# A change to a kernel

A Trainium2 kernel in raw Bass. Each change is traced through the code before it is run; then its result is given, and at the end why.

## The inputs

From the reference program:

~~~python
kernel_name = 'mk_gnn_resnorm_d4_gnn_r64_90af4f'
~~~

The reference program's inputs, by name, type and shape:

~~~text
x: float32 [50000, 128]
src: int32 [25000]
dst: int32 [25000]
edge_attr_128: float32 [25000, 128]
edge_weight: float32 [25000]
L0_gnn_weight: float32 [128, 128]
L0_gnn_bias: float32 [128]
L1_gnn_W: float32 [5, 128, 128]
L1_gnn_b: float32 [5, 128]
L1_gnn_gamma: float32 [5, 128]
L1_gnn_beta: float32 [5, 128]
L2_gnn_W: float32 [128, 128]
L2_gnn_b: float32 [128]
L2_gnn_We: float32 [128, 128]
L2_gnn_be: float32 [128]
L3_gnn_coeffs_t: float32 [3]
L3_gnn_lin_weight: float32 [3, 128, 128]
L3_gnn_lin_bias: float32 [3, 128]
L3_gnn_att_src: float32 [3, 1, 4, 32]
L3_gnn_att_dst: float32 [3, 1, 4, 32]
~~~

## The kernel

This version passes the check below. Parts that the changes do not touch are left out, as marked.

~~~python
import concourse.bass as bass
from concourse import mybir
from contextlib import ExitStack
F32, BF16, I32, U8 = mybir.dt.float32, mybir.dt.bfloat16, mybir.dt.int32, mybir.dt.uint8
ALU, ACT, AX = mybir.AluOpType, mybir.ActivationFunctionType, mybir.AxisListType
P, D = 128, 128
N, E = 50000, 25000
TE = 125
T = E // TE
GR = 4
U = 2 * GR
IT = T // U
TG = T // 2
NG = 5
RG = NG * GR
# ... lines 16 to 24 left out
NJ = 13
CHUNKS = NC_ // NJ
SLOTS = 3
# ... lines 28 to 31 left out
def build(nc, x0, src, dst, ea, ew, w0, b0, w1, b1, gamma, beta, w2, b2, we, be, coef, linw, linb, asrc, adst, out):
    assert CHUNKS % SLOTS == 0 and T * TE == E and IT * U == T and NI * NB * GR == T and NB % NG == 0 and NB % 2 == 0 and CHUNKS * NJ == NC_ and CHUNKS % 2 == 0
    ctx = ExitStack()
    def sb(name, shape, dt=F32):
        return ctx.enter_context(nc.sbuf_tensor(name, shape, dt))
    phase = []
    def sem(name):
        phase.append(nc.alloc_semaphore(name=name))
        return phase[-1]
    def end_phase():
        with nc.Block() as block:
            @block.gpsimd
            def _(pool):
                nc.clear_and_free_semaphores(phase)
        phase.clear()
    def sems(name, n):
        return [sem(f"{name}{i}") for i in range(n)]
    def pool_sems(name, n):
        return [ctx.enter_context(nc.semaphore(f"{name}{i}")) for i in range(n)]
    def dram(name, shape, dt=F32):
        return nc.dram_tensor(name, shape, dt).ap()
# ... lines 53 to 59 stand in the diff
        x1 = dram("x1", (N, D))
        x2n = dram("x2n", (N, D + 1))
        x3 = dram("x3", (N, D))
        xt_d = dram("xt_d", (N, D + 2 * HEADS))
        ad_d = dram("ad_d", (N, HEADS))
        lastpos = dram("lastpos", (N, 1), I32)
        pair_d = dram("pair_d", (T * P, 2))
        hi_d = dram("hi_d", (TG, P), U8)
        tabs = [dram(f"tab{i}", (POS, D)) for i in range(3)]
        big = sb("big", [P, T * (D + HEADS)])
        keyrow = sb("keyrow", [P, TP * P], U8)
        ident = sb("ident", [P, P])
        iota_f = sb("iota_f", [P, NC_ + 1])
        iota_h = sb("iota_h", [P, NC_ + 2], mybir.dt.float16)
        part_i = sb("part_i", [P, 1], I32)
        part_f = sb("part_f", [P, 1])
        ones = sb("ones", [P, P])
        minus_half = sb("minus_half", [P, NC_ + 1])
# ... lines 78 to 87 left out
        WR = sb("WR", [P, NG, GR * P])
# ... lines 89 to 96 left out
        G = sb("G", [P, RG, D + HEADS])
        Y = sb("Y", [P, RG, D])
# ... lines 99 to 102 left out
        UT = sb("UT", [P, GR, P])
        UO = sb("UO", [P, GR, P])
# ... lines 105 to 116 left out
        col = sb("col", [P, 8])
# ... lines 118 to 130 left out
        tt = sb("tt", [P, NJ])
        cf = sb("cf", [P, NG * P + GR * P])
        rows4 = sb("rows4", [4, 2 * D])
        PS = ctx.enter_context(nc.psum_tensor("PS", [P, 8, 4, P], F32))
        CAR, SUM, PA, PB, PC, ACC1, ACC2 = 0, 1, 3, 5, 7, 6, 7
        def bank(b, n=512):
            return PS[:, b, :, :].rearrange("p a b -> p (a b)")[:, 0:n]
        def steady(eng, *values):
            for v in values:
                if not isinstance(v, int):
                    eng.lower_val(v)
            eng.wait_ge(s_go, 1)
# ... lines 143 to 147 left out
        def link(eng, name, ins):
            s, v = chain[name]
            ins.then_inc(s, 1)
            chain[name] = (s, v + 1)
            eng.wait_ge(s, v + 1)
        s_dve, s_go = (ctx.enter_context(nc.semaphore(n)) for n in ("s_dve", "s_go"))
# ... lines 154 to 162 left out
        W3 = [big[0:TG, 4300 + P * k:4300 + P * k + P].bitcast(BF16).rearrange("p (g i) -> p g i", g=2) for k in range(3)]
        KEEP, VA, VB = [tview(k) for k in range(10, 13)]
        FA, FB = (big[0:TG, 5000 + 256 * k:5256 + 256 * k].rearrange("p (g i) -> p g i", g=2) for k in range(2))
# ... lines 166 to 168 left out
        s_ms, s_ld, s_id, s_tr, s_ky, s_tp, s_zf = (sem(n) for n in ("s_ms", "s_ld", "s_id", "s_tr", "s_ky", "s_tp", "s_zf"))
        s_tl, s_cr, s_cf, s_cs = (sem(n) for n in ("s_tl", "s_cr", "s_cf", "s_cs"))
        with nc.Block() as block:
            @block.sync
            def _(sp):
                sp.wait_ge(s_ms, 3)
                n = 0
                for g in range(2):
                    lo = g * TG * TE
                    for t_, v in ((DI, dst), (SI, src), (WF, ew)):
                        sp.dma_start(t_[:, g, 1:TE + 1],
                                     v[lo:lo + TG * TE].rearrange("(t e) -> t e", e=TE)).then_inc(s_ld, 16)
                        n += 1
                prev = dst[0:E].rearrange("(t e) -> t e", e=TE)
                with nc.allow_non_contiguous_dma(reason="one edge of each tile"):
                    sp.dma_start(DI[1:TG, 0, 0:1], prev[0:TG - 1, TE - 1:TE]).then_inc(s_ld, 16)
                    sp.dma_start(DI[:, 1, 0:1], prev[TG - 1:T - 1, TE - 1:TE]).then_inc(s_ld, 16)
                    sp.dma_start(DI[:, 0, TE + 1:TE + 2], prev[1:TG + 1, 0:1]).then_inc(s_ld, 16)
                    sp.dma_start(DI[0:TG - 1, 1, TE + 1:TE + 2], prev[TG + 1:T, 0:1]).then_inc(s_ld, 16)
                sp.wait_ge(s_ky, 1)
                sp.dma_start(keys_d.rearrange("(g t) i -> t g i", g=2), RT).then_inc(s_tp, 16)
                sp.wait_ge(s_tp, 16)
                flat = keys_d.rearrange("t i -> (t i)")
# ... lines 192 to 198 stand in the diff
                sp.wait_ge(s_cs, 96)
            @block.scalar
            def _(act):
                act.wait_ge(s_zf, 1)
                av = agg[0:TAIL0, :].rearrange("(p n) f -> p n f", n=NC_)
                zv = ZB.rearrange("p (n f) -> p n f", f=D)
                for c in range(CHUNKS):
                    act.dma_start(av[:, c * NJ:(c + 1) * NJ, :], zv).then_inc(s_zf, 16)
                act.dma_start(agg[TAIL0:N, :], ZB[0:TAIL, 0:D]).then_inc(s_zf, 16)
                act.wait_ge(s_zf, 1 + 16 * (CHUNKS + 1))
            @block.gpsimd
            def _(pool):
                pool.iota(iota_i, pattern=[[1, NC_ + 1]], base=0, channel_multiplier=0).then_inc(s_id, 1)
                pool.iota(part_i[:], pattern=[[0, 1]], base=0, channel_multiplier=1).then_inc(s_id, 1)
            @block.vector
            def _(dve):
                nc.vector.memset(ZB, 0.0).then_inc(s_zf, 1)
# ... lines 216 to 239 left out
                for g in range(2):
# ... lines 241 to 243 left out
                    nc.vector.tensor_scalar(PUT[:, g, :], DF[:, g, :], float(N), None, ALU.subtract)
# ... lines 245 to 256 left out
                nc.vector.memset(col[:], 0.0).then_inc(s_ky, 1)
                nc.vector.tensor_scalar(KP8[:, :, 2:TE + 2], endrow[:, :, e], -1.0, 1.0, ALU.mult, ALU.add)
                nc.vector.memset(FA, 0.0)
                nc.vector.memset(FB, 0.0)
# ... lines 261 to 264 left out
                for again in range(2):
                    for k, (f, v) in enumerate(((FA, VA), (FB, VB))):
# ... lines 267 to 273 left out
                    nc.vector.tensor_copy(tails[:, 0, :], FA[:, :, TE])
                    nc.vector.tensor_copy(tails[:, 1, :], FB[:, :, TE])
# ... lines 276 to 287 left out
                for k in range(3):
                    link(dve, "dve", nc.vector.tensor_copy(W3[k], VB))
                    if k < 2:
                        link(dve, "dve", nc.vector.tensor_copy(VA, W3[k]))
                        link(dve, "dve", nc.vector.tensor_tensor(VB, VB, VA, ALU.subtract))
# ... lines 293 to 296 left out
                for k, o in enumerate(outs):
# ... lines 298 to 311 left out
            def _(pe):
                pe.wait_ge(s_ky, 2)
                for k, v in enumerate((KT, WF, SF, DGI, PUT, endrow, SEL)):
# ... lines 315 to 317 left out
                for k in range(3):
                    for g in range(2):
                        ins = nc.tensor.matmul(bank(4 + k)[0:1, TG * g:TG * g + TG], tails[:, k, g:g + 1],
# ... lines 321 to 332 left out
        hi, lo = hip[:, :, 0:T], lop[:, :, 0:T]
# ... lines 334 to 341 left out
        s_w = sem("s_w")
        a_idx, a_lr, a_mask, a_row, a_aggT, a_aggC, a_y, a_yc, a_ch, a_hot, a_hist = (
            sem("a_" + n) for n in "idx lr mask row aggT aggC y yc ch hot hist".split())
# ... lines 345 to 366 left out
        def two_stages(eng, one, two, rest=lambda i, h: None):
            one(0, 0)
            rest(0, 0)
            with eng.Fori(0, IT - 1) as i:
# ... lines 371 to 382 left out
        with nc.Block() as block:
# ... lines 384 to 418 left out
            def _(dve):
# ... lines 420 to 423 left out
                link(dve, "dve", nc.vector.tensor_copy(hi, tmp_i))
                link(dve, "dve", nc.vector.scalar_tensor_tensor(lo, hi, -float(NC_), nod, ALU.mult, ALU.add))
                for op, lim, sg in ((ALU.is_lt, 0.0, 1.0), (ALU.is_ge, float(NC_), -1.0)):
                    link(dve, "dve", nc.vector.tensor_scalar(tmp, lo, lim, sg, op, ALU.mult))
                    link(dve, "dve", nc.vector.tensor_tensor(hi, hi, tmp, ALU.subtract))
                    link(dve, "dve", nc.vector.scalar_tensor_tensor(lo, tmp, float(NC_), lo, ALU.mult, ALU.add))
                link(dve, "dve", nc.vector.tensor_scalar(tail_m, nod, float(TAIL0), None, ALU.is_ge))
                link(dve, "dve", nc.vector.tensor_scalar(nod, nod, float(TAIL0), None, ALU.subtract))
                link(dve, "dve", nc.vector.tensor_tensor(nod, nod, hi, ALU.subtract))
                link(dve, "dve", nc.vector.tensor_tensor(nod, nod, tail_m, ALU.mult))
                link(dve, "dve", nc.vector.tensor_tensor(hi, hi, nod, ALU.add))
# ... lines 435 to 440 left out
                link(dve, "dve", nc.vector.tensor_scalar(edge_p[:, 2:3], edge_p[:, 0:1], 1.0, None, ALU.subtract))
                link(dve, "dve", nc.vector.tensor_scalar(hi, hi, edge_p[:, 0:1], edge_p[:, 2:3], ALU.mult, ALU.add))
# ... lines 443 to 481 left out
                nc.vector.tensor_copy(deg[:, 0, :], bank(ACC1, NCOL))
                nc.vector.tensor_copy(deg[:, 1, :], bank(ACC2, NCOL))
# ... lines 484 to 491 left out
            def _(pe):
                accs = [bank(a, NCOL) for a in (ACC1, ACC2)]
# ... lines 494 to 540 left out
        before = big[:, 2400:2400 + P]
        upto = big[:, 2600:2600 + P]
        s_rows, s_pre, s_lp, s_lps, s_ns = (sem(n) for n in ("s_rows", "s_pre", "s_lp", "s_lps", "s_ns"))
        EMPTY = (TE + 1) * T + T - 1
        with nc.Block() as block:
            @block.vector
            def _(dve):
# ... lines 548 to 550 left out
                nc.vector.tensor_reduce(col[:, 0:1], deg[:, 1, 0:NC_], AX.X, ALU.add)
# ... lines 552 to 554 left out
                link(dve, "dve", nc.vector.tensor_copy(col[:, 1:3], PS[:, 0, 0, 0:2]))
                nc.vector.tensor_scalar(qf, iota_f[:, 0:NCOL], 0.0, 1.0, ALU.mult, ALU.add)
                link(dve, "dve", nc.vector.tensor_copy(cum[:, NC_:NCOL], col[:, 2:3]))
                link(dve, "dve", nc.vector.tensor_tensor_scan(cum[:, 0:NC_], qf[:, 0:NC_], deg[:, 1, 0:NC_],
                                                             col[:, 1:2], ALU.mult, ALU.add))
                link(dve, "dve", nc.vector.tensor_scalar(cum, cum, 1.0, None, ALU.subtract))
# ... lines 561 to 565 left out
                link(dve, "dve", nc.vector.tensor_tensor(qf, qf, has, ALU.subtract))
# ... lines 567 to 586 left out
            def _(pe):
                pe.wait_ge(s_rows, 1)
                nc.tensor.matmul(PS[:, 0, 0, 0:1], before, col[:, 0:1], start=True, stop=True)
                nc.tensor.matmul(PS[:, 0, 0, 1:2], upto, deg[:, 1, NC_:NCOL], start=True, stop=False)
                nc.tensor.matmul(PS[:, 0, 0, 1:2], ones[:], col[:, 0:1], start=False, stop=True).then_inc(s_pre, 1)
# ... lines 592 to 612 left out
        def chunks(eng, slots=2):
            with eng.Fori(0, CHUNKS // slots) as i:
# ... lines 615 to 617 left out
        def areas(widths, at=0, slots=2):
            got = []
            for w in widths:
                got.append([big[:, at + s * NJ * w:at + (s + 1) * NJ * w].rearrange("p (n f) -> p n f", f=w)
                            for s in range(slots)])
                at += slots * NJ * w
            return got
        def one_ahead(eng, one, two):
            one(0, 0, 0)
            with eng.Fori(0, CHUNKS // SLOTS - 1) as i:
# ... lines 628 to 637 left out
        def ln_stats(dve, V, c, s, n, st, per=2):
# ... lines 639 to 641 left out
            ins.then_inc(st[s], 1)
            steady(dve, per * n + 1)
            dve.wait_ge(st[s], per * n + 1)
            for j in range(nj):
                ins = nc.vector.bn_aggr(mv[0:np_, s, j, :], st6[0:np_, j, :])
            ins.then_inc(st[s], 1)
        def ln_scale(pool, c, s, n, st, ps, ready):
            np_, nj = size(c)
            steady(pool, 2 * n + 2)
            pool.wait_ge(st[s], 2 * n + 2)
# ... lines 652 to 668 left out
        def ln_inverse(dve, c, s, n, rooted, fix, ready):
# ... lines 670 to 672 left out
            t = tt[0:np_, 0:nj]
# ... lines 674 to 685 left out
        def norm_pass(tag, loads, V, X, xw, into, make_v, extra_x=None, pe_part=None, prelude=None,
                      pool_part=None, after=None):
            ld, vr, rdy, done, stored, st, xtra, used, ps, rooted, fix = (sems(tag + n, SLOTS) for n in (
                "_ld", "_v", "_rdy", "_x", "_st", "_s", "_xt", "_us", "_ps", "_rt", "_fx"))
            pre = sem(tag + "_pre")
            with nc.Block() as block:
                @block.sync
                def _(sp):
                    if prelude:
                        prelude[0](sp, pre)
                    for c, s, n in chunks(sp, SLOTS):
                        np_, nj = size(c)
                        sp.wait_ge(vr[s], n)
                        for buf, t, w in loads:
                            sp.dma_start(buf[s][0:np_, 0:nj, :], chunk(t, c, w)).then_inc(ld[s], 16)
# ... lines 701 to 704 left out
                def _(dve):
                    if prelude:
                        dve.wait_ge(pre, prelude[1])
                    def to_stats(c, s, n):
                        steady(dve, 16 * len(loads) * (n + 1), n)
                        dve.wait_ge(ld[s], 16 * len(loads) * (n + 1))
# ... lines 711 to 713 left out
                        ln_stats(dve, V[s], c, s, n, st, 3 if pool_part else 2)
                    if pool_part:
                        def with_variance(c, s, n):
                            to_stats(c, s, n)
                            np_, nj = size(c)
                            dve.wait_ge(st[s], 3 * n + 2)
                            nc.vector.tensor_scalar(vv[0:np_, s, 0:nj], mv[0:np_, s, 0:nj, 1], EPS, None,
                                                    ALU.add).then_inc(st[s], 1)
# ... lines 722 to 726 left out
                def _(act):
                    def root(c, s, n):
                        np_, nj = size(c)
                        steady(act, 3 * n + 3, n)
                        act.wait_ge(st[s], 3 * n + 3)
# ... lines 732 to 755 left out
                def _(pool):
                    if pool_part:
                        pool_part(pool)
                    else:
                        for c, s, n in chunks(pool, SLOTS):
                            ln_scale(pool, c, s, n, st, ps, rdy)
# ... lines 762 to 764 left out
        m_sum = sem("m_sum")
# ... lines 766 to 786 left out
        g_got, g_cp = ctx.enter_context(nc.semaphore("g_got")), sem("g_cp")
# ... lines 788 to 802 left out
        l_w, l_wr, l_base, l_m, l_rows, l_keep, l_pad, l_first, l_bz, l_bv, l_wp = (
            sem("l_" + n) for n in "w wr base m rows keep pad first bz bv wp".split())
        l_ft, l_sc, l_bk, l_ev, l_dg, l_he, l_mu, l_lr, l_hl, l_hc, l_z, l_za, l_zc, l_xc, l_mk, l_bn, l_bn2, l_st, l_col, l_pw = (
            sem("l_" + n) for n in "ft sc bk ev dg he mu lr hl hc z za zc xc mk bn bn2 st col pw".split())
        l_tab, l_wc = sems("l_tab", NG), sems("l_wc", NG)
        S = [u[:].rearrange("p s f -> p (s f)") for u in UR]
        QR = cf[:, 0:NG * P].rearrange("p (r f) -> p r f", r=NG)
        BD = cf[:, NG * P:NG * P + GR * P]
# ... lines 811 to 822 left out
        def every_group(eng):
            with eng.Fori(0, NI) as i:
                for q in range(NB):
                    yield i, q
        def lagged(eng, one, two):
            one(0, 0)
            with eng.Fori(0, NI - 1) as i:
# ... lines 830 to 838 left out
        def stores_before(l, k, i, q):
            return 2 * NI * (round_of(l, k) + 1) + NB // NG * i + q // NG
        def is_last(i, q):
            return isinstance(i, int) and i == NI - 1 and q == NB - 1
        def weight_row(c):
            return WR[0:3, c, 0:GR * P // 2].bitcast(BF16)
        def l1_loads(sp, i, q):
            n = NB * i + q
            tile = n * GR
            c = q % NG
            sp.dma_start(weight_row(c), w_d[:, bass.ds(tile * P, GR * P)]).then_inc(l_wc[c], 16)
            sp.dma_start(QR[0:GR, c, :], q_d.rearrange("(t f) -> t f", f=P)[bass.ds(tile, GR), :]).then_inc(l_wc[c], 16)
        def l1_stores(sp, l, k):
            if k == 0:
                for q in range(NG):
                    l1_loads(sp, 0, q)
            def stored(i, q, load):
                sp.wait_ge(l_ev, group_no(l, k, i, q) + 3)
                sp.dma_start(rows_of(tab_out(k), (NB * i + q) * GR), group_of(Y, q % NG)).then_inc(l_tab[q % NG], 16)
                if load:
                    l1_loads(sp, i + (q + NG) // NB, (q + NG) % NB)
# ... lines 860 to 862 left out
            for q in range(NB):
                stored(NI - 1, q, k == 0 and q + NG < NB)
        def l1_gather(pool, l, k):
            stored = 16 * 2 * NI * (round_of(l, k) + 1)
            steady(pool, stored)
            for q in range(NG):
                pool.wait_ge(l_tab[q], stored)
            for t in range(T):
                n = t // GR
                if t % U == 0 and n >= NG - 1:
                    free = round_of(l, k) * GPR + n - NG + 4
# ... lines 874 to 879 left out
        flatY, flatG = Y[:].rearrange("p s f -> p (s f)"), G[:].rearrange("p s f -> p (s f)")
# ... lines 881 to 891 left out
        QF, QI, REST, HAS, GF = (flatG[:, T * k:T * k + T] for k in range(5))
        QI = QI.bitcast(I32)
        LOF = flatG[:, 5 * T:6 * T]
        G2 = flatG[:, 8 * T:9 * T].bitcast(I32)
        SELP = [v.rearrange("p (j k n) -> p j k n", j=2, k=2) for v in (
            flatG[:, 0:4 * T], flatG[:, 4 * T:8 * T], flatY[:, 4 * T:8 * T])]
        GS = flatY[:, 0:2 * T].rearrange("p (t k) -> p t k", k=2)
        WV = flatY[:, 2 * T:4 * T].rearrange("p (k t) -> p k t", k=2)
        rowbuf = cf[0:1]
        tile_keep = rowbuf[:, 0:T]
        run = rowbuf[:, T:3 * T + 2].rearrange("p (k t) -> p k t", k=2)
        AB = UT[0:TG].rearrange("p s f -> p (s f)").rearrange("p (g i k) -> p g i k", g=2, k=2)
        SAD = UO[0:TG].rearrange("p s f -> p (s f)").rearrange("p (k g i) -> p k g i", k=2, g=2)
        KPS, KP = (OT[0:TG].rearrange("p s f -> p (s f)")[:, 2 * P * b:2 * P * b + 2 * P]
                   .rearrange("p (g i) -> p g i", g=2) for b in range(2))
        A5 = KPS
        HI8 = HT[0:TG, 1, 0:P // 4].bitcast(U8)
        tail = HT[0:TG, 2, 0:6].rearrange("p (k g) -> p k g", g=2)
        cin1 = HT[0:TG, 2, 8:12].rearrange("p (k g) -> p k g", g=2)
        C3 = big[:, T * P:T * P + 3 * T].rearrange("p (k t) -> p k t", k=3)
        GP = flatG[:, 0:9 * T].rearrange("p (m k t) -> p m k t", m=3, k=3)
        part12 = HT[:, 3, 0:12]
        all12 = HT[:, 3, 16:28]
        rcols = HT[:, 3, 32:36]
        rr = HT[:, 3, 40:49].rearrange("p (m k) -> p m k", m=3)
# ... lines 917 to 928 stand in the diff
            rows_ab = AB.rearrange("p g i k -> p g (i k)")
            sp.dma_start(table, rows_ab).then_inc(o_st, 16)
            sp.wait_ge(o_h8, 1)
# ... lines 932 to 946 stand in the diff
                sp.wait_ge(o_en, g + 1)
                sp.dma_start(rows_of(tabs[2], GR * g), group_of(Y, g % NG)).then_inc(l_tab[g % NG], 16)
                if g + NG < GPR:
                    sp.wait_ge(l_xc, g + 1)
                    coefficient_rows(g + NG)
        def scalars_pool(pool):
            pool.wait_ge(o_idx, 1)
            for r in range(SR):
                pool.wait_ge(o_st, 16 * (r + 1))
                for t in range(TG, T):
                    pool.indirect_dma_start(GS[:, t, :], None, pair_d, bass.IndirectOffsetOnAxis(
                        ap=G2[:, t:t + 1], axis=0)).then_inc(o_got, 16)
        def scalars_dve(dve):
            e = slice(1, TE + 1)
            dve.wait_ge(o_ld, 32)
            for k in range(2):
                ins = nc.vector.tensor_copy(AB[:, :, :, k], SAD[:, k, :, :])
# ... lines 964 to 970 left out
            link(dve, "dve", nc.vector.tensor_tensor(QF, QF, HAS, ALU.subtract))
            link(dve, "dve", nc.vector.tensor_scalar(HAS, REST, float(T), None, ALU.is_ge))
            link(dve, "dve", nc.vector.tensor_tensor(QF, QF, HAS, ALU.add))
            nc.vector.memset(col[:, 7:8], 0.0).then_inc(o_hi, 1)
# ... lines 975 to 988 left out
            link(dve, "dve", nc.vector.tensor_copy(tile_keep, bank(5)[0:1, 0:T]))
# ... lines 990 to 995 left out
            def picked(r, n):
                dve.wait_ge(o_pg, HALF * r + n + 1)
                b = (HALF * r + n) % 3
                if HALF * r + n >= 3:
                    dve.wait_ge(o_rd, HALF * r + n - 2)
# ... lines 1001 to 1003 left out
            def added(r, n):
                dve.wait_ge(o_tt, HALF * r + n + 1)
                nc.vector.tensor_reduce(GS[:, 2 * n:2 * n + 2, :], SELP[(HALF * r + n) % 3], AX.X, ALU.add).then_inc(o_rd, 1)
            for r in range(SR):
# ... lines 1008 to 1012 left out
                for g in range(2):
# ... lines 1014 to 1016 left out
                    else:
                        link(dve, "dve", nc.vector.memset(col[:, 7:8], 0.0))
# ... lines 1019 to 1022 left out
                for k in range(2):
                    for g in range(2):
                        ins = nc.vector.tensor_tensor_scan(AB[:, g, e, k], KPS[:, g, e], PS[0:TG, 4, 2 * k + g, e],
                                                           0.0, ALU.mult, ALU.add)
                link(dve, "dve", ins)
                nc.vector.tensor_copy(tail[:, 0:2, :], AB[:, :, TE, :].rearrange("p g k -> p k g")).then_inc(o_tl, 1)
                dve.wait_ge(o_cr, 2 * r + 2)
                for k in range(2):
                    ins = nc.vector.tensor_tensor_scan(run[:, k, 1:T + 1], tile_keep, bank(5)[0:1, T * k:T * k + T],
                                                       0.0, ALU.mult, ALU.add)
                ins.then_inc(o_tl, 1)
                dve.wait_ge(o_cr, 2 * r + 3)
                link(dve, "dve", nc.vector.tensor_copy(cin1.rearrange("p k g -> p (k g)"), PS[0:TG, 6, 0, 0:4]))
                for k in range(2):
                    for g in range(2):
                        ins = nc.vector.scalar_tensor_tensor(AB[:, g, e, k], KP[:, g, e], cin1[:, k, g:g + 1],
                                                             AB[:, g, e, k], ALU.mult, ALU.add)
                ins.then_inc(o_ab, 1)
                dve.wait_ge(o_ab, r + 2)
                for k in range(2):
                    nc.vector.tensor_tensor(SAD[:, k, :, e], SAD[:, k, :, e], AB[:, :, e, k], ALU.add)
                if r < SR - 1:
# ... lines 1045 to 1050 stand in the diff
                PS[:, 4:6, :, :].rearrange("p b s c -> p (b s) c")[:, 0:6, 0:TG].rearrange("p (k g) c -> p k g c", g=2),
                EC.unsqueeze(1).to_broadcast([P, 3, 2, TG]), ALU.mult))
            for m in range(3):
                ins = nc.vector.tensor_tensor(GP[:, m, :, :], C3[:, m, :].unsqueeze(1).to_broadcast([P, 3, T]), C3,
                                              ALU.mult)
            link(dve, "dve", ins)
            nc.vector.tensor_reduce(part12[:, 0:3], C3, AX.X, ALU.add)
            nc.vector.tensor_reduce(part12[:, 3:12].rearrange("p (m k) -> p m k", m=3), GP, AX.X, ALU.add)
            nc.vector.memset(col[:, 7:8], 0.0).then_inc(o_sm, 1)
            dve.wait_ge(o_rt, 1)
            nc.vector.tensor_copy(all12, PS[:, 4, 0, 0:12])
            link(dve, "dve", nc.vector.tensor_copy(rcols[:, 0:3], PS[:, 4, 1, 0:3]))
            nc.vector.tensor_tensor(r1s, rcols[:, 0:3], all12[:, 0:3], ALU.mult)
            link(dve, "dve", nc.vector.tensor_tensor(rr, rcols[:, 0:3].unsqueeze(2).to_broadcast([P, 3, 3]),
                                                     rcols[:, 0:3].unsqueeze(1).to_broadcast([P, 3, 3]), ALU.mult))
            link(dve, "dve", nc.vector.tensor_tensor(rr, rr, all12[:, 3:12].rearrange("p (m k) -> p m k", m=3),
                                                     ALU.mult))
            for k in range(2):
                nc.vector.tensor_reduce(s12[:, k:k + 1], r1s, AX.X, ALU.add)
                nc.vector.tensor_reduce(s12[:, 2 + k:3 + k], rr.rearrange("p m k -> p (m k)"), AX.X, ALU.add)
            link(dve, "dve", nc.vector.memset(col[:, 7:8], 0.0))
            nc.vector.tensor_scalar(col[:, 0:1], s12[:, 0:1], 1.0 / N, None, ALU.mult)
            nc.vector.tensor_scalar(col[:, 1:2], s12[:, 2:3], 1.0 / N, None, ALU.mult).then_inc(l_st, 1)
            for g in range(GPR):
                dve.wait_ge(o_ex, g + 1)
                if g >= NG:
                    dve.wait_ge(l_tab[g % NG], 16 * (g // NG))
                nc.vector.tensor_copy(group_of(Y, g % NG), PS[:, 2 + g % 2, :, :]).then_inc(o_en, 1)
        def scalars_pe(pe):
            def to_columns():
                for k in range(2):
                    for g in range(2):
                        ins = nc.tensor.transpose(PS[:, 7, 2 * k + g, 0:TG], AB[:, g, :, k], ident[0:TG, 0:TG])
# ... lines 1084 to 1089 left out
            pe.wait_ge(l_rows, 1)
            for g in range(2):
                ins = nc.tensor.matmul(bank(5)[0:1, TG * g:TG * g + TG], tail[:, 2, g:g + 1], ident[0:TG, 0:TG],
                                       start=True, stop=True)
            ins.then_inc(o_cr, 1)
            for r in range(SR):
# ... lines 1096 to 1109 left out
                for k in range(2):
                    for g in range(2):
                        ins = nc.tensor.matmul(bank(5)[0:1, T * k + TG * g:T * k + TG * g + TG], tail[:, k, g:g + 1],
                                               ident[0:TG, 0:TG], start=True, stop=True)
                ins.then_inc(o_cr, 1)
                pe.wait_ge(o_tl, 2 * r + 3)
                for k in range(2):
                    for g in range(2):
                        ins = nc.tensor.matmul(PS[0:TG, 6, 0, 2 * k + g:2 * k + g + 1],
                                               run[:, k, TG * g:TG * g + TG], ones[0:1, 0:1], start=True, stop=True)
                ins.then_inc(o_cr, 1)
                if r < SR - 1:
                    pe.wait_ge(o_ab, r + 2)
                    to_columns()
            pe.wait_ge(o_co, 1)
            for k, v in enumerate((A5, SAD[:, 0, :, :], SAD[:, 1, :, :])):
                for g in range(2):
                    s = 2 * k + g
                    ins = nc.tensor.transpose(PS[:, 4 + s // 4, s % 4, 0:TG], v[:, g, :], ident[0:TG, 0:TG])
            ins.then_inc(o_c3, 1)
# ... lines 1130 to 1149 stand in the diff
        def scaled_identity(act, l, k, i, q):
            h, g = q % 2, group_no(l, k, i, q)
            steady(act, g + 1)
            act.wait_ge(l_ft, g + 1)
            act.wait_ge(l_sc, g + 1)
            for j in range(GR):
                ins = nc.scalar.activation(M[:, GR * h + j, :], ident[:], ACT.Copy,
                                           scale=wz[:, bass.ds((NB * i + q) * GR + j, 1)])
            ins.then_inc(l_dg, 1)
        def weighted_act(act, l, k):
            for i, q in every_group(act):
                scaled_identity(act, l, k, i, q)
        def turned_act(act, l):
            for i, q in every_group(act):
                h, n, g = q % 2, (l - 1) * GPR + NB * i + q, group_no(l, 0, i, q)
                steady(act, n + 1, g + 3, g + 1)
                act.wait_ge(l_za, n + 1)
                nc.scalar.activation(bank(ZB_[h]), zt_at((NB * i + q) * GR), ACT.Relu,
# ... lines 1168 to 1172 left out
        def kept_act(act, l):
# ... lines 1174 to 1178 left out
            def rows_out(i, q):
# ... lines 1180 to 1182 left out
                act.wait_ge(l_tab[q % NG], before)
                nc.scalar.copy(group_of(Y, q % NG), PS[:, BK_[q % 2], :, :]).then_inc(l_ev, 1)
# ... lines 1185 to 1188 left out
        def l1_pe(pe, l, k):
            def forward(i, q):
# ... lines 1191 to 1194 left out
                for j in range(GR):
                    s = GR * (q % NG) + j
                    pe.wait_ge(l_got[s], 16 * (2 * NI * round_of(l, k) + NB // NG * i + q // NG + 1))
# ... lines 1198 to 1203 left out
                if k == 0:
                    m = (l - 1) * GPR + n
                    pe.wait_ge(l_wc[q % NG], 32 * (NB // NG * NI * (l - 1) + NB // NG * i + q // NG + 1))
                    nc.tensor.matmul(bank(V_[h]), ones_h[:], weight_row(q % NG), start=True, stop=True).then_inc(l_wp, 1)
# ... lines 1208 to 1212 left out
            def backward(i, q):
# ... lines 1214 to 1216 left out
                if k == 0:
                    nc.tensor.matmul(bank(BK_[h]), QR[:, q % NG, :], BD, start=True, stop=False)
# ... lines 1219 to 1226 left out
        def l1_dve(dve, l, k):
            last = k == NL - 1
            def leaky_nodes(i, q):
# ... lines 1230 to 1232 left out
                nc.vector.scalar_tensor_tensor(HTR[q % 2][:].rearrange("p s f -> p (s f)"),
                                               zt_at((NB * i + q) * GR), lk[:, 2:3], bank(ZB_[q % 2]),
                                               ALU.mult, ALU.add).then_inc(l_hl, 1)
            def scanned(i, q):
# ... lines 1237 to 1239 left out
                if k == 0:
                    dve.wait_ge(l_he, n + 1)
                    nc.vector.scalar_tensor_tensor(half, bank(FT_[h]), lk[:, 2:3], half, ALU.mult,
# ... lines 1243 to 1247 left out
                    nc.vector.scalar_tensor_tensor(bank(V_[h]), half, lk[:, 3:4], bank(V_[h]), ALU.add,
# ... lines 1249 to 1259 left out
                nc.vector.tensor_tensor_scan(S[h], keyrow[:, bass.ds(tile * P, GR * P)],
                                             bank(V_[h] if k == 0 else FT_[h]), S[1 - h][:, GR * P - 1:GR * P],
                                             ALU.mult, ALU.add).then_inc(l_sc, 1)
                if last:
                    dve.wait_ge(l_sc, g + 3)
                    mk = HTR[h][:].rearrange("p s f -> p (s f)")
                    nc.vector.scalar_tensor_tensor(mk, keyrow[:, bass.ds(tile * P + 1, GR * P)], 1.0, S[h],
                                                   ALU.subtract, ALU.mult).then_inc(l_mk, 1)
# ... lines 1268 to 1270 left out
            def rows_out(i, q):
# ... lines 1272 to 1275 left out
                dve.wait_ge(l_tab[q % NG], 16 * stores_before(l, k, i, q))
                nc.vector.tensor_tensor(group_of(Y, q % NG), PS[:, BK_[h], :, :],
# ... lines 1278 to 1282 left out
        def totals(dve, l):
            dve.wait_ge(l_bn, GPR * l)
            nc.vector.memset(col[:, 5:6], 0.0)
            nc.vector.bn_aggr(mvL[:], stL[:].rearrange("p a b -> p (a b)")).then_inc(l_bn2, 1)
            dve.wait_ge(l_bn2, 3 * (l - 1) + 1)
            nc.vector.tensor_scalar(col[:, 0:1], mvL[:, 0:1], -float(POS) / N, None, ALU.mult)
            nc.vector.tensor_tensor(col[:, 4:5], mvL[:, 0:1], mvL[:, 0:1], ALU.mult).then_inc(l_bn2, 1)
            dve.wait_ge(l_bn2, 3 * (l - 1) + 2)
            nc.vector.tensor_tensor(col[:, 4:5], col[:, 4:5], mvL[:, 1:2], ALU.add).then_inc(l_bn2, 1)
            dve.wait_ge(l_bn2, 3 * (l - 1) + 3)
            nc.vector.tensor_scalar(col[:, 1:2], col[:, 4:5], float(POS) / N, None, ALU.mult).then_inc(l_st, 1)
        NCOEF = 7
        def inverse_deviation(pool, l):
            steady(pool, NCOEF * (l - 1) + 3)
            pool.wait_ge(l_col, NCOEF * (l - 1) + 3)
            nc.gpsimd.tensor_tensor(col[:, 3:4], col[:, 1:2], minus_half[:, 0:1], ALU.pow).then_inc(l_pw, 1)
        def coefficients(dve, l):
            v = NCOEF * (l - 1)
            dve.wait_ge(l_st, l)
            nc.vector.tensor_tensor(col[:, 2:3], col[:, 0:1], col[:, 0:1], ALU.mult).then_inc(l_col, 1)
            dve.wait_ge(l_col, v + 1)
            nc.vector.tensor_tensor(col[:, 1:2], col[:, 1:2], col[:, 2:3], ALU.subtract).then_inc(l_col, 1)
            dve.wait_ge(l_col, v + 2)
            nc.vector.tensor_scalar(col[:, 1:2], col[:, 1:2], EPS, None, ALU.add).then_inc(l_col, 1)
            dve.wait_ge(l_pw, l)
            nc.vector.tensor_tensor(scol[:], col[:, 3:4], gb[:, 0, bass.ds(l - 1, 1)], ALU.mult).then_inc(l_col, 1)
            dve.wait_ge(l_col, v + 4)
            nc.vector.tensor_tensor(col[:, 2:3], col[:, 0:1], scol[:], ALU.mult).then_inc(l_col, 1)
            dve.wait_ge(l_col, v + 5)
            nc.vector.tensor_tensor(tcol[:], gb[:, 1, bass.ds(l - 1, 1)], col[:, 2:3], ALU.subtract).then_inc(l_col, 1)
# ... lines 1313 to 1318 left out
        def over_layers(eng, program):
            program(0)
            with eng.Fori(1, NL) as l:
                program(l)
        s_gb, l_fin, l_rb = sem("s_gb"), sem("l_fin"), sem("l_rb")
        with nc.Block() as block:
            @block.sync
            def _(sp):
# ... lines 1327 to 1346 left out
                for q in range(NG):
# ... lines 1348 to 1350 left out
            def _(pool):
# ... lines 1352 to 1359 left out
                for q in range(NG):
                    pool.wait_ge(l_tab[q], 16 * 2 * NI * (NL * (NL - 1) + 1))
                pool.wait_ge(l_first, 16)
                pool.indirect_dma_start(G[:, 0, 0:D], None, tabs[2], bass.IndirectOffsetOnAxis(
                    ap=first_i[:, 0:1], axis=0)).then_inc(l_g0, 16)
            @block.vector
            def _(dve):
                dve.wait_ge(s_gb, 32)
                def layer(l):
                    if isinstance(l, int):
                        link(dve, "dve", nc.vector.tensor_scalar(mcol[:], PS[:, ACC1, 0, 0:1], 1.0 / N, None, ALU.mult))
                        nc.vector.tensor_scalar(HT[:, 0, :], ones[:], mcol[:, 0:1], None, ALU.mult).then_inc(l_base, 1)
                        dve.wait_ge(l_w, 32)
                        dve.wait_ge(l_m, 2)
                        nc.vector.tensor_copy(row_a[:], PS[:, PB, 0, :])
                        link(dve, "dve", nc.vector.tensor_copy(row_b[:], PS[:, PB, 1, :]))
                        nc.vector.tensor_scalar(rows4[:, 0:D], row_b[0:4, :], ident[0:4, 0:1], None, ALU.mult)
                        link(dve, "dve", nc.vector.tensor_scalar(rows4[:, D:2 * D], row_a[0:4, :], ident[0:4, 1:2],
                                                                 None, ALU.mult))
                        link(dve, "dve", nc.vector.tensor_tensor(rows4[:, 0:D], rows4[:, 0:D], rows4[:, D:2 * D],
# ... lines 1380 to 1385 stand in the diff
                        link(dve, "dve", nc.vector.memset(cf[:], 0.0))
                        for u in S:
                            link(dve, "dve", nc.vector.memset(u[:, GR * P - 1:GR * P], 0.0))
                        for sm in (l_ft, l_sc, l_bk, l_ev, l_z, l_za, l_zc):
                            credit(sm, 2)
                        credit(l_pad, 1)
                    else:
                        coefficients(dve, l)
                        dve.wait_ge(l_w, 32 * l + 32)
                        nc.vector.tensor_tensor(BD.rearrange("p (s f) -> p s f", f=D), wide(bias, P, GR),
                                                ident[:, 0:GR].unsqueeze(2).to_broadcast([P, GR, D]), ALU.mult)
                        nc.vector.tensor_scalar(HT[:, 0, :], ones[:], lk[:, 3:4], None, ALU.mult)
                        nc.vector.tensor_tensor(wplus[:], wmat[:], ident[:], ALU.add).then_inc(l_wr, 1)
                        dve.wait_ge(l_bz, l)
                        nc.vector.tensor_tensor(bias_z[:], PS[:, BK_[1], 0, :], bias[:], ALU.add).then_inc(l_bv, 1)
                        dve.wait_ge(l_bv, l)
                        for k in range(NL):
                            l1_dve(dve, l, k)
# ... lines 1404 to 1477 left out
        c_w, c_one, c_lc, c_idx, c_lr, c_mask, c_ch, c_row, c_sum, c_evac, c_cnt, c_root, c_inv, c_wm, c_t, c_y = (
            sem("c_" + n) for n in "w one lc idx lr mask ch row sum evac cnt root inv wm t y".split())
# ... lines 1480 to 1483 left out
        with nc.Block() as block:
# ... lines 1485 to 1526 left out
            def _(dve):
# ... lines 1528 to 1532 left out
                link(dve, "dve", nc.vector.tensor_copy(loc_cnt, bank(CNT, T)[0:1, :]))
# ... lines 1534 to 1606 left out
            def _(pe):
                pe.wait_ge(c_lc, 1)
                nc.tensor.matmul(bank(CNT, T)[0:1, :], ones[:, 0:1], lastc[:, 0:T], start=True, stop=True).then_inc(c_lc, 1)
# ... lines 1610 to 1650 left out
        W3 = big[:, at + 5 * D:at + 6 * D]
# ... lines 1652 to 1662 left out
        d_w, d_p, d_m, d_ready, d_r1, d_r1b = (sem("d_" + n) for n in "w p m ready r1 r1b".split())
        d_ld, d_x2y, d_st, d_ps, d_rdy, d_x3, d_o, d_sx, d_so = (sems("dd_" + n, SLOTS) for n in (
            "ld x2y st ps rdy x3 o sx so".split()))
        d_t, d_tc, d_z, d_v1, d_u, d_uc, d_q, d_oc = (sem("d_" + n) for n in "t tc z v1 u uc q oc".split())
# ... lines 1667 to 1673 left out
        with nc.Block() as block:
# ... lines 1675 to 1744 left out
            def _(dve):
                credit(d_t, 2 * QA)
                dve.wait_ge(d_w, 16 * 7)
                nc.vector.tensor_scalar(W3, LW[:, 0, :], CF[:, 0:1], None, ALU.mult)
                link(dve, "dve", nc.vector.tensor_scalar(A3, AC[:, :, 0], CF[:, 0:1], None, ALU.mult))
                for b in (1, 2):
                    nc.vector.scalar_tensor_tensor(W3, LW[:, b, :], CF[:, b:b + 1], W3, ALU.mult, ALU.add)
# ... lines 1752 to 1762 left out
                nc.vector.tensor_copy(col[:, 6:7], ones[:, 0:1]).then_inc(d_p, 1)
                dve.wait_ge(d_m, 1)
                nc.vector.tensor_copy(W3X, bank(PA, DX))
                nc.vector.tensor_copy(B3X, bank(PA + 1, DX)).then_inc(d_ready, 1)
# ... lines 1767 to 1793 left out
                def transformed(c, s, n):
                    np_, nj = size(c)
                    dve.wait_ge(d_so[s], 32 * n)
                    for q, js in groups(c, 3):
                        dve.wait_ge(d_q, before_chunk(c, QB) + q + 1)
                        ins = nc.vector.tensor_tensor(
                            O3[s][0:np_, js[0]:js[-1] + 1, :],
                            bank(6 + q % 2, 3 * DX).rearrange("p (j f) -> p j f", f=DX)[0:np_, 0:len(js), :],
# ... lines 1802 to 1858 left out
            def _(pe):
                pe.wait_ge(d_p, 1)
                nc.tensor.transpose(PS[:, PA, 0, :], W3, ident[:])
                nc.tensor.matmul(PS[:, PA, 1, 0:2 * HEADS], W3, IDA[:, D:DX], start=True, stop=True)
                nc.tensor.matmul(bank(PA + 1, DX), B3C, IDA, start=True, stop=True).then_inc(d_m, 1)
                pe.wait_ge(d_ready, 1)
                def two_steps(gs, turned, product):
                    for k, (q, js) in enumerate(gs):
# ... lines 1867 to 1888 left out
                def transform(c, s, n):
# ... lines 1890 to 1895 left out
                    def product(q, js):
# ... lines 1897 to 1900 left out
                        for j in js:
                            ins = nc.tensor.matmul(bank(6 + q % 2, 512)[0:np_, (j % 3) * DX:(j % 3 + 1) * DX],
# ... lines 1903 to 1912 left out
        GX = flatG[:, 0:U * DX].rearrange("p (s f) -> p s f", f=DX)
        e_idx, e_cp = sem("e_idx"), sem("e_cp")
# ... lines 1915 to 1961 left out
        f_al, f_t, f_v, f_tv, f_c, f_b, f_s, f_st, f_x, f_e = (sem("f_" + n) for n in "al t v tv c b s st x e".split())
        with nc.Block() as block:
            @block.vector
            def _(dve):
# ... lines 1966 to 1976 left out
                for back in range(2):
                    link(dve, "dve", nc.vector.tensor_scalar(pen[:], (endrow if back else newseg)[:], -BIG, None,
                                                             ALU.mult))
                    sl = slice(last, first - 1, -1) if back else slice(first, last + 1)
                    for rescan in range(2):
                        for g in range(2):
                            for q in range(HEADS):
                                o = FW[:, g, q, sl]
                                nc.vector.tensor_tensor_scan(
                                    o, pen[:, g, sl], (FW if back else ALT)[:, g, q, sl],
                                    cin[:, g, q:q + 1] if rescan else -BIG, ALU.add, ALU.max)
                        link(dve, "dve", nc.vector.memset(col[:, 7:8], 0.0))
                        if rescan:
                            continue
                        nc.vector.tensor_copy(tval[:], FW[:, :, :, (first if back else last)])
                        for q in range(HEADS):
                            nc.vector.tensor_reduce(tpen[:, :, q], pen[:, :, first:last + 1], AX.X, ALU.min)
                        nc.vector.memset(col[:, 7:8], 0.0).then_inc(f_v, 1)
                        dve.wait_ge(f_tv, back + 1)
                        link(dve, "dve", nc.vector.tensor_copy(run4[:, 0:2, :], PS[0:HEADS, 2:4, :, :].rearrange(
                            "p a b c -> p a (b c)")[:, :, 0:T]))
                        t_all = slice(T - 1, None, -1) if back else slice(0, T)
                        link(dve, "dve", nc.vector.tensor_tensor_scan(run4[:, 2, t_all], run4[:, 0, t_all],
                                                                     run4[:, 1, t_all], -BIG, ALU.add, ALU.max))
                        if back:
# ... lines 2002 to 2006 left out
                        dve.wait_ge(f_b, back + 1)
                        link(dve, "dve", nc.vector.tensor_copy(cin[:].rearrange("p g q -> p (g q)"),
                                                               PS[0:TG, 4, 0, 0:HG]))
                nc.vector.memset(col[:, 7:8], 0.0).then_inc(f_s, 1)
                dve.wait_ge(f_st, 1)
                for g in range(2):
                    for q in range(HEADS):
                        ins = nc.vector.tensor_tensor(AL[:, TG * g:TG * g + TG, q], AL[:, TG * g:TG * g + TG, q],
                                                      PS[:, 5 + g, q, 0:TG], ALU.subtract)
                ins.then_inc(f_x, 1)
            @block.tensor
            def _(pe):
# ... lines 2019 to 2023 left out
                for back in range(2):
                    pe.wait_ge(f_v, back + 1)
                    for k, v in enumerate((tpen, tval)):
                        for g in range(2):
                            ins = nc.tensor.transpose(bank(2 + k)[0:HEADS, TG * g:TG * g + TG], v[:, g, :],
                                                      ident[0:TG, 0:TG])
                    ins.then_inc(f_tv, 1)
                    pe.wait_ge(f_c, back + 1)
# ... lines 2032 to 2046 left out
        h_mask, h_lr, h_z, h_ch, h_row, h_sum, h_d, h_y = (sem("h_" + n) for n in "mask lr z ch row sum d y".split())
        h_put = pool_sems("h_put", U)
        def local_sum(jj):
            return bank((CAR, PB)[jj // 2])[0:1, XW * (jj % 2):XW * (jj % 2) + XW]
        with nc.Block() as block:
# ... lines 2052 to 2065 left out
            def _(dve):
# ... lines 2067 to 2093 left out
                def finished(i, h):
# ... lines 2095 to 2106 left out
                    nc.vector.tensor_tensor(
                        Y[:, GR * h:GR * h + GR, :].rearrange("p s (q c) -> p (s q) c", c=CH),
                        bank(SUM + h).rearrange("p (s c) -> p s c", c=CH),
# ... lines 2110 to 2157 left out
~~~

## The check

Each version is built for the chip and then run in the instruction-level simulator with its race detector on. The run must end, and the outputs must be finite and agree with the reference within bounds. A version can fail by a data race, a semaphore race, a deadlock, NaN or inf, wrong values, a read of memory that it has not written, or a refusal by the build. The simulator fills memory that was never written with NaN and refuses most reads of bytes that still belong to an earlier tile. The race detector takes semaphore waits and drains, with what follows from them, as order. Queue order serves between TensorE's matmuls and transposes, except in the row-tile case below; on another engine it does not order a compute instruction's write after an earlier compute instruction's read, whatever the distance. It also counts as data races, when nothing orders them, two engines on one PSUM bank and 32-partition quadrant, reads included; two matmuls from different row tiles of one tiling mode into one bank and quadrant; and two Pool instructions in which different Q7 cores both read or both write the same 16 partitions, the cores being counted from each operand's start partition. A wait on an engine's compute instruction covers its earlier compute instructions. Most reads of SBUF or PSUM bytes last written under another tensor's name are refused, padding included.

## Change 1, to the kernel above

~~~diff
--- before.py
+++ after.py
@@ -53,7 +53,9 @@
     with ctx:
         keys_d = dram("keys_d", (T, P), U8)
         keep_d = dram("keep_d", (T, P), U8)
-        coef_d = dram("coef_d", (3, T * P))
+        coef_d = dram("coef_d", (T * P,))
+        coef_b = dram("coef_b", (27, T * P), BF16)
+        rows_d = dram("rows_d", (9, D), BF16)
         w_d = dram("w_d", (3, T * P), BF16)
         q_d = dram("q_d", (T * P,))
         agg = dram("agg", (N, D))
@@ -192,7 +194,7 @@
                 sp.dma_start(keyrow[:, 0:T * P], flat.partition_broadcast(P)).then_inc(s_tp, 16)
                 sp.dma_start(keyrow[:, T * P:TP * P], flat[0:U * P].partition_broadcast(P)).then_inc(s_tp, 16)
                 sp.wait_ge(s_cf, 1)
-                for row, v in ((coef_d[0, :], FA), (q_d, FB), (w_d[0, :], W3[0]), (w_d[1, :], W3[1]), (w_d[2, :], W3[2])):
+                for row, v in ((coef_d, FA), (q_d, FB), (w_d[0, :], W3[0]), (w_d[1, :], W3[1]), (w_d[2, :], W3[2])):
                     sp.dma_start(row.rearrange("(g t i) -> t g i", g=2, i=P), v).then_inc(s_cs, 16)
                 sp.dma_start(keep_d.rearrange("(g t) i -> t g i", g=2), KP8).then_inc(s_cs, 16)
                 sp.wait_ge(s_tp, 48)
@@ -917,12 +919,31 @@
         r1s = HT[:, 3, 52:55]
         s12 = HT[:, 3, 56:60]
         (o_ld, o_ab, o_st, o_idx, o_got, o_hi, o_h8, o_hr, o_oh, o_ct, o_tb, o_pg, o_tt, o_v, o_vt, o_tl, o_cr,
-         o_co, o_cs, o_c3, o_sm, o_ex, o_rt, o_rd, o_en) = (
-            sem("o_" + n) for n in ("ld ab st idx got hi h8 hr oh ct tb pg tt v vt tl cr co cs c3 sm ex rt rd en").split())
+         o_co, o_cs, o_c3, o_sm, o_ex, o_rt, o_rd, o_en, o_rp, o_cb) = (
+            sem("o_" + n) for n in ("ld ab st idx got hi h8 hr oh ct tb pg tt v vt tl cr co cs c3 sm ex rt rd en rp cb").split())
         o_cf = sems("o_cf", NG)
         SR = NL - 1
+        CB = [flatY[0:TG, 384 * a:384 * a + 384].bitcast(BF16).rearrange("p (k g i) -> p k g i", k=3, g=2) for a in range(3)]
+        R3 = flatY[0:TG, 1152:1152 + 768].rearrange("p (k g i) -> p k g i", k=3, g=2)
+        H3 = flatG[0:TG, 1800:1800 + 768].rearrange("p (k g i) -> p k g i", k=3, g=2)
+        RP = WR[0:3, 0, 256:448].bitcast(BF16).rearrange("p (b f) -> p b f", b=3)
+        R27 = WR[0:27, 1, 256:320].bitcast(BF16)
+        RR, RH = (WR[0:3, k, 256:384] for k in (2, 3))
+        def C27(g):
+            return WR[0:27, g % NG, 0:256].bitcast(BF16)
+        def coefficient_parts(eng, b):
+            for a in range(3):
+                for k in range(3):
+                    eng.dma_start(coef_b[9 * b + 3 * a + k, :].rearrange("(g t i) -> t g i", g=2, i=P),
+                                  CB[a][:, k, :, :]).then_inc(o_cs, 16)
+        def split(dve, parts, value, back):
+            for a, part in enumerate(parts):
+                link(dve, "dve", nc.vector.tensor_copy(part, value))
+                if a < 2:
+                    link(dve, "dve", nc.vector.tensor_copy(back, part))
+                    link(dve, "dve", nc.vector.tensor_tensor(value, value, back, ALU.subtract))
         def scalars_sp(sp):
-            for k, row in enumerate((coef_d[0, :], q_d)):
+            for k, row in enumerate((coef_d, q_d)):
                 sp.dma_start(SAD[:, k, :, :], row.rearrange("(g t i) -> t g i", g=2, i=P)).then_inc(o_ld, 16)
             sp.wait_ge(o_ab, 1)
             table = pair_d.rearrange("(g t i) k -> t g (i k)", g=2, i=P)
@@ -932,15 +953,21 @@
             sp.dma_start(hi_d, HI8).then_inc(o_hr, 16)
             sp.wait_ge(o_hr, 16)
             sp.dma_start(HIR, hi_d.rearrange("t i -> (t i)").partition_broadcast(P)).then_inc(o_hr, 16)
+            sp.wait_ge(l_rows, 2)
+            sp.dma_start(rows_d.rearrange("(b k) f -> k b f", k=3), RP).then_inc(o_rp, 16)
+            sp.wait_ge(o_rp, 16)
+            for b in range(3):
+                for a in range(3):
+                    sp.dma_start(R27[9 * b + 3 * a:9 * b + 3 * a + 3, :], rows_d[3 * b:3 * b + 3, :]).then_inc(o_rp, 16)
             for r in range(1, SR):
                 sp.wait_ge(o_ab, r + 1)
                 sp.dma_start(table, rows_ab).then_inc(o_st, 16)
-            sp.wait_ge(o_co, 1)
-            for k, v in enumerate((A5, SAD[:, 0, :, :], SAD[:, 1, :, :])):
-                sp.dma_start(coef_d[k, :].rearrange("(g t i) -> t g i", g=2, i=P), v).then_inc(o_cs, 16)
-            sp.wait_ge(o_cs, 48)
+            sp.wait_ge(o_cb, 1)
+            for b in range(2):
+                coefficient_parts(sp, b)
+            sp.wait_ge(o_cs, 16 * 27)
             def coefficient_rows(g):
-                sp.dma_start(WR[0:3, g % NG, :], coef_d[0:3, GR * g * P:GR * (g + 1) * P]).then_inc(o_cf[g % NG], 16)
+                sp.dma_start(C27(g), coef_b[:, GR * g * P:GR * (g + 1) * P]).then_inc(o_cf[g % NG], 16)
             for g in range(NG):
                 coefficient_rows(g)
             for g in range(GPR):
@@ -1045,6 +1072,11 @@
                     dve.wait_ge(o_tb, r + 2)
                     nc.vector.tensor_copy(CT.rearrange("p (s t) -> p s t", s=4), PS[:, 7, :, 0:TG]).then_inc(o_ct, 1)
             nc.vector.tensor_copy(A5, AB[:, :, :, 0]).then_inc(o_co, 1)
+            nc.vector.tensor_copy(R3[:, 0, :, :], AB[:, :, :, 0])
+            link(dve, "dve", nc.vector.tensor_copy(R3[:, 1:3, :, :].rearrange("p k g i -> p (k g i)"),
+                                                   SAD.rearrange("p k g i -> p (k g i)")))
+            split(dve, CB, R3, H3)
+            nc.vector.memset(col[:, 5:6], 0.0).then_inc(o_cb, 1)
             dve.wait_ge(o_c3, 1)
             link(dve, "dve", nc.vector.tensor_tensor(
                 C3.rearrange("p k (g t) -> p k g t", g=2),
@@ -1130,20 +1162,23 @@
             pe.wait_ge(o_sm, 1)
             nc.tensor.matmul(PS[:, 4, 0, 0:12], ones[:], part12, start=True, stop=True)
             nc.tensor.transpose(PS[:, 4, 1, 0:3], rows4[0:3, 0:D], ident[0:3, 0:3]).then_inc(o_rt, 1)
+            pe.wait_ge(o_rp, 160)
             for g in range(GPR):
-                c = WR[0:3, g % NG, :]
+                c = C27(g)
                 pe.wait_ge(o_cf[g % NG], 16 * (g // NG) + 16)
                 if g >= 2:
                     pe.wait_ge(l_xc, g - 1)
                     pe.wait_ge(o_en, g - 1)
-                nc.tensor.matmul(bank(g % 2), rows4[0:3, 0:D], c, start=True, stop=True)
+                nc.tensor.matmul(bank(g % 2), R27, c, start=True, stop=True)
                 for j in range(GR):
-                    ins = nc.tensor.matmul(PS[:, 2 + g % 2, j, :], c[:, P * j:P * j + P], rows4[0:3, 0:D],
+                    ins = nc.tensor.matmul(PS[:, 2 + g % 2, j, :], c[:, P * j:P * j + P], R27,
                                            start=True, stop=True)
                 ins.then_inc(o_ex, 1)
             pe.wait_ge(l_xc, GPR)
             pe.wait_ge(o_en, GPR)
         def scalars_act(act):
+            act.wait_ge(o_cb, 1)
+            coefficient_parts(act, 2)
             for g in range(GPR):
                 act.wait_ge(o_ex, g + 1)
                 nc.scalar.copy(zt_at(GR * g), bank(g % 2)).then_inc(l_xc, 1)
@@ -1380,6 +1415,10 @@
                                                                  ALU.add))
                         nc.vector.scalar_tensor_tensor(rows4[:, 0:D], bias[0:4, :], ident[0:4, 2:3], rows4[:, 0:D],
                                                        ALU.mult, ALU.add).then_inc(l_rows, 1)
+                        dve.wait_ge(l_rows, 1)
+                        link(dve, "dve", nc.vector.tensor_copy(RR, rows4[0:3, 0:D]))
+                        split(dve, [RP[:, b, :] for b in range(3)], RR, RH)
+                        nc.vector.memset(col[:, 5:6], 0.0).then_inc(l_rows, 1)
                         scalars_dve(dve)
                         dve.wait_ge(l_keep, 16)
                         nc.vector.memset(keyrow[:, T * P:TP * P], 1.0)
~~~

### Trace

1. Hunks in order.
 - DRAM: `coef_d` becomes `(T * P,)`. `coef_b` (27, T*P) bf16 and `rows_d` (9, D) bf16 are new.
 - Setup store: `coef_d[0, :]` becomes `coef_d`.
 - Scalars block: new semaphores `o_rp` and `o_cb`; views `CB` and `R3` in `flatY`, `H3` in `flatG`, `RP`/`R27`/`RR`/`RH`/`C27` in `WR`; helpers `coefficient_parts` and `split`.
 - `scalars_sp`: waits `l_rows` 2, one store to `rows_d`, nine loads to `R27`, then 18 stores into `coef_b`, a wait on `o_cs` for 432, and 27-row loads.
 - `scalars_dve`: two copies into `R3`, a split into `CB`, a memset raising `o_cb`.
 - `scalars_pe`: waits `o_rp` 160; K=27 bf16 matmuls into banks 0..3.
 - `scalars_act`: waits `o_cb`, nine stores.
 - Layer 0 on the Vector engine: a split of `rows4` into `RP`, with a second `l_rows` increment.

2. Sizes. T=200, TG=100, `RG`=20. `flatY` holds 2560 floats. `CB` takes 0:384, 384:768 and 768:1152, each 768 bf16 = 3*2*128. `R3` takes 1152:1920 = 768 floats. `flatG` holds 20*(128+HEADS), at least 2580, and `H3` ends at 2568. `WR` slots hold 512 floats: `C27` 0:256 (512 bf16), `RP` 256:448 in slot 0 (384 bf16 = 3*128), `R27` 256:320 in slot 1 (128 bf16), `RR` and `RH` 256:384 in slots 2 and 3. Nothing overlaps within `WR`.

3. Does the algebra hold? `rows_d.rearrange("(b k) f -> k b f", k=3)` puts part b of row k at row 3b+k. The load copies rows 3b..3b+2 to `R27[9b+3a ...]`, so partition 9b+3a+k holds part b of row k. `coefficient_parts` puts part a of coefficient k in row 9b+3a+k. Summing 27 products gives (sum of a parts)*(sum of b parts) for each k. Three bf16 parts carry about 24 bits, so values stay close to fp32. The order of coefficients is AB's k=0, then SAD 0, then SAD 1, matching the old `(A5, SAD[:, 0], SAD[:, 1])`.

4. Does the `l_rows` change break a wait? `rows4` increments it to 1, `dve.wait_ge(l_rows, 1)` follows, then `RR` is copied under a link. In `split`, each of the seven instructions is linked: part 0 copy, back copy, subtract, the same for part 1, and the part 2 copy. The memset then lifts `l_rows` to 2. PE's `pe.wait_ge(l_rows, 1)` is still satisfied, and SP's wait for 2 precedes the store of `RP`. No cycle: that memset comes before `scalars_dve`.

5. `o_rp`: one store gives 16, SP waits 16, nine loads give 160, and `pe.wait_ge(o_rp, 160)` equals the full total. Closed.

6. `o_cs`: SP issues 9*2 = 18 and Act issues 9, so 27*16 = 432, the exact wait. Both queues wait for `o_cb` first. The sum of all increments is required, so no subset meets it. All of `coef_b` has landed before `coefficient_rows(0)`.

7. Slot reuse of `C27`. g=0..4 load slots 0..4. At g=0 SP waits `o_en` 1 and `l_xc` 1 and then reloads slot 0 for group 5; PE finished group 0 before `o_ex` 1, on which both depend. A middle trip, g=22, reloads slot 2 for group 27 after `o_en` 23. The last, g=49, waits `o_en` 50. PE's `o_cf` threshold for g=5 is 32, matching two loads. The loads stop at column 256, so `R27` in slot 1 survives.

8. Do the copies to Y destroy `CB` too early? `group_of(Y, 0)` is written after `o_ex` 1, which follows `o_cf`, which follows `o_cs` 432. All stores out of `CB` are finished by then.

9. Old tenants of `flatY`: `GS` 0:400, `WV` 400:800, `SELP[2]` 800:1600. The visible Vector reads through `added` come before several links in the last round. Reads of `WV` by PE and other views made in left-out lines 881 to 891 cannot be checked. `GP` ends at 1800, exactly where `H3` begins.

10. Operands. Transfers of bf16 to bf16 on SP and Act need no cast. PE operands both start at partition 0, both are bf16, and outputs are fp32 in PSUM of at most 512 columns. The subtract in `split` has three free dimensions, as the existing `C3` multiply does. All Vector operands start at partition 0.

11. Now the neighbours of the copies into `R3`. In the last round, r = SR-1, the order on the Vector engine is:
 - `ins.then_inc(o_ab, 1)` and `dve.wait_ge(o_ab, r + 2)`;
 - `nc.vector.tensor_tensor(SAD[:, k, :, e], SAD[:, k, :, e], AB[:, :, e, k], ALU.add)` for k=0 and k=1, no increment;
 - `if r < SR - 1:` is false, so the wait on `o_tb` is skipped;
 - `tensor_copy(A5, AB[:, :, :, 0]).then_inc(o_co, 1)`, with no Vector wait on `o_co`;
 - `tensor_copy(R3[:, 0, :, :], AB[:, :, :, 0])`, no wait;
 - the linked copy whose source is `SAD.rearrange("p k g i -> p (k g i)")`.

12. Is the read of `AB` ordered? AB's last writes are the `scalar_tensor_tensor` instructions covered by `o_ab`, which is waited on. Yes.

13. Is the read of `SAD` ordered after the two adds? `link` issues its instruction first and waits afterwards, so the link around the `R3[:, 1:3]` copy orders only what follows it. The last Vector wait before the copy is on `o_ab`, raised before the adds. Columns 1..125 of both SAD halves are therefore written and then read with only queue order between. The Trainium skill's VectorE page says the DRAIN between Vector instructions does not make a same-engine read-after-write safe. It also records that one intervening op removed the stale read on silicon, and two stand here; yet that is no semaphore or drain for a detector that takes only those, with what follows from them, as order between two Vector instructions.

14. Did this pair exist before? No. The old readers of the final SAD were PE's transposes and SP's stores, both behind `o_co`, which covers the adds. Earlier rounds reread SAD only after several linked instructions. The new copy is the first Vector read of the final SAD, and the wait on `o_cb` comes much later.

15. Weighing. Layout, counts, algebra and slot reuse close. The one open pair is the final SAD add against the copy `R3[:, 1:3]`, met on every schedule because no Vector wait lies between. Values would probably come out right in order, so the expected first report is a data race on `UO`. What remains uncertain is whether the detector counts this read-after-write at a distance of two instructions.

Verdict before the run: it fails with a data race (chance of passing: 14 in 100).

### Result

The version failed with a data race.

~~~text
RaceCondition: Single-core race (core 0)
READ(UO) without proper synchronization with prior op WRITE(UO) which is DVE instruction #3184, but this READ is only synchronized with DVE instructions through #3183.
Prior Instruction I-9902 : DVE TensorTensor wait:S[o_ab]>=5 out=[dt.float32@UO_set+1:[[512, 100], [128, 2], [1, 125]]] in=[dt.float32@UO_set+1:[[512, 100], [128, 2], [1, 125]], dt.float32@UT_set+2:[[512, 100], [256, 2], [2, 125]]] op=AluOpType.add 
Current Instruction I-9906 : DVE TensorCopy out=[dt.float32@Y_set+1408:[[2560, 100], [1, 512]]] in=[dt.float32@UO_set:[[512, 100], [1, 512]]]  update:S[s_dve]++1
~~~

## Trying a fix

Step 13 found it: I-9902 on `UO` is the second `SAD` add (#3184), I-9906 the linked `R3[:, 1:3]` copy, synchronized only through #3183. A Vector wait between them is needed; `o_co`, raised by the `A5` copy behind both adds, already counts it.

~~~diff
--- before.py
+++ after.py
@@ -1073,4 +1073,5 @@
                     nc.vector.tensor_copy(CT.rearrange("p (s t) -> p s t", s=4), PS[:, 7, :, 0:TG]).then_inc(o_ct, 1)
             nc.vector.tensor_copy(A5, AB[:, :, :, 0]).then_inc(o_co, 1)
+            dve.wait_ge(o_co, 1)
             nc.vector.tensor_copy(R3[:, 0, :, :], AB[:, :, :, 0])
             link(dve, "dve", nc.vector.tensor_copy(R3[:, 1:3, :, :].rearrange("p k g i -> p (k g i)"),
~~~

A wait on the `A5` copy covers both earlier adds, so the copy out of `SAD` is ordered after them. `o_co` has one visible increment, issued just before the wait, so no deadlock or changed threshold follows. The risk left is a fault hidden so far: likely an old reader of `Y` or `G` defined in left-out lines 881 to 891, or a tolerance miss. The printed waits make both less probable. Chance of passing: 82 in 100.

The patched version passed the check.

The pass confirms that the missing order was the only fault that the check reports; the patched version was not run on a chip. One detail of the try is false: "the second `SAD` add". The output starts at `UO_set+1`, which is k=0; k=1 would start at 257. The try also says that the printed waits make a tolerance miss less probable; waits do not bear on the rounding of the values. The patch cures the fault. Its forecast guessed at left-out lines 881 to 891.

## Why change 1 failed

The rule, from the check: outside the Tensor engine a read after a write needs a semaphore wait or drain, and a wait on an engine's compute instruction covers its earlier compute instructions. Before the change `o_co` protected every printed reader of the final `SAD`.

Harm on a chip is unclear: one intervening Vector op removed the stale read that the VectorE page describes. Three stand after the k=0 add, two after k=1.

The trace in hindsight. The forecast of a data race was right, and for the right cause; steps 13 and 14 decided it and hold. Step 15's distance of two is right for the k=1 add, but its "one open pair" is too few: the k=0 add was open as well. The reported pair starts at that add and has three instructions between, the k=1 add, the `A5` copy and the `R3[:, 0, :, :]` copy. The message settles the doubt whether the detector counts this read. The pass of the patched version, which keeps the rest, settles for the check step 9's doubt about old `flatY` tenants, which rested on left-out lines. The counts 160, 432, 32 and the seven linked instructions recount correctly.

To carry over. When a change adds a read on an engine other than the Tensor engine, find the waits and drains before that read and check that together they cover every earlier write of the same bytes. The last trip of a loop that skips a wait is one place to look. A link on the reader itself does not order the read after them.
